# A change to a kernel

A Trainium2 kernel in raw Bass. Each change is traced through the code before it is run; then its result is given, and at the end why.

## The inputs

From the reference program:

~~~python
kernel_name = 'mk_lm_tower_d1_tok_ids768_r4_75cf07'
~~~

The reference program's inputs, by name, type and shape:

~~~text
x: int32 [4, 512]
L0_tok_row_emb_W: float32 [100, 96]
L0_tok_col_emb_W: float32 [200, 96]
L0_attn_norm1_w: float32 [192]
L0_attn_in_proj_W: float32 [192, 1025]
L0_attn_conv_w: float32 [640, 4]
L0_attn_conv_b: float32 [640]
L0_attn_dt_bias: float32 [1]
L0_attn_A_log: float32 [1]
L0_attn_D: float32 [1]
L0_attn_ssm_norm_w: float32 [384]
L0_attn_out_proj_W: float32 [384, 192]
L0_attn_norm2_w: float32 [192]
L0_attn_mlp_W1: float32 [192, 768]
L0_attn_mlp_W2: float32 [768, 192]
L0_ffn_Wg: float32 [192, 4]
L0_ffn_bg: float32 [4]
L0_ffn_W1: float32 [4, 192, 768]
L0_ffn_b1: float32 [4, 768]
L0_ffn_W2: float32 [4, 768, 192]
L0_ffn_b2: float32 [4, 192]
~~~

## The kernel

This version passes the check below. Parts that the changes do not touch are left out, as marked.

~~~python
from contextlib import ExitStack
import concourse.bass as bass
from concourse import mybir
F32 = mybir.dt.float32
BF16 = mybir.dt.bfloat16
F32R = mybir.dt.float32r
I32 = mybir.dt.int32
ALU = mybir.AluOpType
ACT = mybir.ActivationFunctionType
AX = mybir.AxisListType
P = 128
NB, S = 4, 512
TB = S // P
NT = NB * TB
D = 192
# ... lines 16 to 19 left out
DI = 2 * D
NS = 128
CT_X = DI // P
NCT = CT_X + 2
TAPS = 4
DF = 4 * D
HT = DF // P
NE = 4
# ... lines 28 to 30 left out
SLOTS = NT + NE - 1
EARLY = NT - TB - (NE - 1)
LATE = SLOTS - EARLY
# ... lines 34 to 36 left out
DT0 = 2 * DI + 2 * NS
COUNT0 = 32
DTC, XBC0 = DI, DI + 2
NW = XBC0 + DI + 2 * NS
def build(nc, a, out):
    with ExitStack() as ctx:
        def sb(name, shape, dt=F32):
            return ctx.enter_context(nc.sbuf_tensor(name, shape, dt))
        def sem(name):
            return ctx.enter_context(nc.semaphore(name))
        sorted_rows = nc.dram_tensor("sorted_rows", [DUMMY + P, ROW], F32, kind="Internal").ap()
        ps = ctx.enter_context(nc.psum_tensor("ps", [P, 8, 512], F32))
        ident = sb("ident", [P, P])
        upto = sb("upto", [P, 1, P])
        before = sb("before", [P, P])
        after = sb("after", [P, P])
        ones = sb("ones", [P, P])
# ... lines 54 to 69 left out
        m1r = sb("m1r", [P, 4, DF], F32R)
        stg0 = sb("stg0", [P, 2, DF])
        n2A = sb("n2A", [KA, 1])
        n2B = sb("n2B", [P, 1])
        m2 = sb("m2", [P, HT, D])
# ... lines 75 to 82 stand in the diff
        rstd2 = sb("rstd2", [P, NB, 2, TB])
        nmr = sb("nmr", [P, NT])
# ... lines 85 to 95 stand in the diff
            tok_i = early("tok_i", [NB, S], I32)
            count_i = early("count_i", [P, S], I32)
            count = early("count", [P, S])
            zeros = early("zeros", [NB, S])
# ... lines 100 to 108 left out
        with ExitStack() as first:
            winr = first.enter_context(nc.sbuf_tensor("winr", [P, 4, NW], F32R))
            uT = first.enter_context(nc.sbuf_tensor("uT", [P, 2, 3, S], F32R))
            empty = first.enter_context(nc.sbuf_tensor("empty", [P, ROW], F32))
        e1r = sb("e1r", [P, NE, 4, DF], F32R)
# ... lines 114 to 129 left out
        xchf = xch[:].rearrange("p a c s -> p (a c) s")
# ... lines 131 to 134 left out
        CE = (slot4(xchf, 0), slot4(xchf, 1))
        MT = (slot4(xchf, 2), slot4(xchf, 3))
        Bw = (slot4(xchf, 4), slot4(xchf, 5))
        junk = sb("junk", [P, DI], BF16)
        b1raw = stg0
        rawA = xchf.rearrange("p c s -> p (c s)")[:, 0:NW]
        rawB = xchf.rearrange("p c s -> p (c s)")[:, NW:2 * NW]
        wB = sb("wB", [P, 2, NB])
        state = sb("state", [P, NB, DI])
# ... lines 144 to 149 left out
        with ExitStack() as first:
            stg1 = first.enter_context(nc.sbuf_tensor("stg1", [P, 2, DF], F32))
        stg = (stg0, stg1)
        rT = sb("rT", [P, 3, S], F32R)
        x2T = state[:].rearrange("p b c -> p (b c)")[:, 0:2 * S].rearrange("p (a s) -> p a s", a=2)
        hT = xchf
# ... lines 156 to 180 left out
        eidf = sb("eidf", [P, LATE])
        addrf = sb("addrf", [P, LATE])
        toward = sb("toward", [P, LATE])
        padf = sb("padf", [P, NE])
# ... lines 185 to 201 stand in the diff
            z_psum z_copied xtok_psum xtok_copied dt_abs dt_exp dt_done av_ready seg_psum g_psum e_ready ce_ready
            mt_ready bw_ready y_psum st_psum st_done gated ssq_done ssqe_ready rr_ready gT_psum gT_copied
# ... lines 204 to 216 stand in the diff
            return ap1.rearrange("(o n) -> o n", o=1).to_broadcast([P, n])
        def z_steps(b, c):
            if b < NB - 1:
# ... lines 220 to 222 left out
        def _(sp):
            sp.dma_start(tok_i[:], a["x"]).then_inc(s["ld_x"], 16)
            sp.wait_ge(s["tab_zero"], 1)
            sp.dma_start(tab[0:NROW, 0, :], a["L0_tok_row_emb_W"]).then_inc(s["ld_tab"], 16)
            sp.dma_start(tab[:, 1, :], a["L0_tok_col_emb_W"][0:P, :]).then_inc(s["ld_tab"], 16)
            sp.dma_start(tab[0:NCOL - P, 2, :], a["L0_tok_col_emb_W"][P:NCOL, :]).then_inc(s["ld_tab"], 16)
            win = a["L0_attn_in_proj_W"]
            n1 = a["L0_attn_norm1_w"].rearrange("(p o) -> p o", o=1)
            for dst, norm, p0, k0, k1 in ((rawA, n1A, 0, 0, KA), (rawB, n1B, 0, KA, D), (rawB, n1B, KB, KA, D)):
                d = dst[p0:p0 + k1 - k0, :]
                sp.dma_start(d[:, 0:DI], win[k0:k1, 0:DI]).then_inc(s["ld_in"], 16)
                sp.dma_start(d[:, XBC0:NW], win[k0:k1, DI:DT0]).then_inc(s["ld_in"], 16)
                sp.dma_start(d[:, DTC:DTC + 1], win[k0:k1, DT0:DT0 + 1], allow_slow_non_contiguous=True).then_inc(s["ld_in"], 16)
                sp.dma_start(norm[p0:p0 + k1 - k0, :], n1[k0:k1, :]).then_inc(s["ld_in"], 16)
            sp.dma_start(convw[:], a["L0_attn_conv_w"].rearrange("(c p) k -> p c k", p=P)).then_inc(s["ld_conv"], 16)
            sp.dma_start(convb[:], a["L0_attn_conv_b"].rearrange("(c p) -> p c", p=P),
                         allow_slow_non_contiguous=True).then_inc(s["ld_conv"], 16)
            for i, n in enumerate(("L0_attn_dt_bias", "L0_attn_A_log", "L0_attn_D")):
                sp.dma_start(scal[:, i:i + 1], bc_rows(a[n], 1)).then_inc(s["ld_scal"], 16)
            sp.dma_start(wout[:], a["L0_attn_out_proj_W"].rearrange("(c p) d -> p c d", p=P)).then_inc(s["ld_out"], 16)
            sp.dma_start(ssmn[:], a["L0_attn_ssm_norm_w"].rearrange("(c p) -> p c", p=P),
                         allow_slow_non_contiguous=True).then_inc(s["ld_out"], 16)
            n2 = a["L0_attn_norm2_w"].rearrange("(p o) -> p o", o=1)
            def load_split(buf, w, signal):
                sp.dma_start(stg[buf][:, 0, :], w[0:KA, :]).then_inc(signal, 16)
                for p0 in (0, KB):
                    sp.dma_start(stg[buf][p0:p0 + KB, 1, :], w[KA:D, :]).then_inc(signal, 16)
            load_split(0, a["L0_attn_mlp_W1"], s["ld_m1"])
            sp.dma_start(n2A[:], n2[0:KA, :]).then_inc(s["ld_m1"], 16)
            for p0 in (0, KB):
                sp.dma_start(n2B[p0:p0 + KB, :], n2[KA:D, :]).then_inc(s["ld_m1"], 16)
            sp.dma_start(m2[:], a["L0_attn_mlp_W2"].rearrange("(c p) d -> p c d", p=P)).then_inc(s["ld_mlp"], 16)
# ... lines 255 to 261 stand in the diff
            b1 = a["L0_ffn_b1"].rearrange("(o e) h -> o e h", o=1)
            sp.wait_ge(s["m1_split"], 1)
            load_split(0, a["L0_ffn_W1"][1], s["ld_e1_even"])
            sp.wait_ge(s["e1_split"], 1)
# ... lines 266 to 277 stand in the diff
                for p0 in range(2):
                    sp.dma_start(b1raw[KB + p0:KB + p0 + 1], b1[:, 2 * i:2 * i + 2]).then_inc(s["ld_b1"], 16)
            def first_row(j):
                return sp.value_load(addr[0:1, bass.ds(j, 1)], min_val=0, max_val=DUMMY)
            def load_x2(j, par, early=False):
                if not early:
                    sp.wait_ge(s["xT_psum"], j - 1)
                sp.dma_start(slot_x[:, par, :], sorted_rows[bass.ds(first_row(j), P), 0:D]
                             ).then_inc(slot_loaded[par], 16)
            def load_h1(j, par, early=False):
                if not early:
                    sp.wait_ge(s["yo_ready"], j - 1)
                    sp.wait_ge(s["ids_ready"], j - 1)
                sp.dma_start(slot_h[:, par, :], sorted_rows[bass.ds(first_row(j), P), D:ROW]
# ... lines 292 to 300 left out
            for j in range(2, EARLY - 3):
                load_x2(j + 3, (j + 1) % 2)
                load_h1(j, j % 2)
                if j == 4:
                    sp.wait_ge(s["table_late"], 1)
                    sp.wait_ge(s["dummy_ready"], 16)
                    for e in range(NE):
                        pad = sp.value_load(padi[0:1, e:e + 1], min_val=0, max_val=DUMMY - P)
                        sp.dma_start(sorted_rows[bass.ds(pad, P), :], sorted_rows[DUMMY:DUMMY + P, :]
# ... lines 310 to 315 left out
            with sp.Fori((EARLY - 1) // 2, (SLOTS - 3) // 2) as i:
# ... lines 317 to 320 left out
            for j in range(SLOTS - 3, SLOTS):
                load_h1(j, j % 2)
        @block.gpsimd
        def _(pool):
            g = nc.gpsimd
            n = [0]
            def link(ins):
                n[0] += 1
                ins.then_inc(s["pool_seq"], 1)
                pool.wait_ge(s["pool_seq"], n[0])
# ... lines 331 to 335 left out
            g.tensor_copy(part[:], part_i[:])
            g.affine_select(out=pick[:], in_=pick[:], compare_op=ALU.is_equal, fill=0.0, base=0,
                            pattern=[[-1, NB], [0, P]], channel_multiplier=1).then_inc(s["consts"], 1)
# ... lines 339 to 344 stand in the diff
            link(g.memset(upto[:], 1.0))
            g.affine_select(out=ident[:], in_=ones[:], compare_op=ALU.is_equal, fill=0.0, base=0,
                            pattern=[[-1, P]], channel_multiplier=1)
            g.affine_select(out=before[:], in_=ones[:], compare_op=ALU.is_ge, fill=0.0, base=-1,
                            pattern=[[1, P]], channel_multiplier=-1)
            g.affine_select(out=after[:], in_=ones[:], compare_op=ALU.is_ge, fill=0.0, base=-1,
                            pattern=[[-1, P]], channel_multiplier=1)
            g.tensor_scalar(slotno[:, 0, :], count[:, 0:LATE], -1.0, None, ALU.add)
            g.tensor_scalar(starts[:, 0, :], count[:, 0:NT], float(P), -float(P), ALU.mult, ALU.add)
# ... lines 354 to 360 left out
            pool.wait_ge(s["ld_m1"], 6 * 16)
            g.tensor_scalar(stg0[:, 0, :], stg0[:, 0, :], n2A[:, 0:1], None, ALU.mult)
            link(g.tensor_scalar(stg0[:, 1, :], stg0[:, 1, :], n2B[:, 0:1], None, ALU.mult))
            def split(raw, dst):
                g.tensor_copy(dst[:, 0, :], raw[:, 0, :])
                link(g.tensor_copy(dst[:, 2, :], raw[:, 1, :]))
                g.tensor_tensor(dst[:, 1, :], raw[:, 0, :], dst[:, 0, :].bitcast(F32), ALU.subtract)
                return g.tensor_tensor(dst[0:KB, 3, :], raw[0:KB, 1, :], dst[0:KB, 2, :].bitcast(F32), ALU.subtract)
            split(stg0, m1r).then_inc(s["m1_split"], 1)
            pool.wait_ge(s["ld_out"], 32)
# ... lines 371 to 373 left out
            pool.wait_ge(s["ld_scal"], 48)
# ... lines 375 to 378 left out
            def split_expert(e):
                q = (e + 1) % 2
                pool.wait_ge(s[("ld_e1_even", "ld_e1_odd")[q]], 48 * (e // 2 + 1))
# ... lines 382 to 388 left out
                g.tensor_tensor(rn[:, q * NB:(q + 1) * NB], ssq2e[:, q * NB:(q + 1) * NB], mhalf[:, 0:NB],
                                ALU.pow).then_inc(s["rn_ready"], 1)
            def pow_second(q):
# ... lines 392 to 397 stand in the diff
                for r in range(q * NB, (q + 1) * NB):
                    g.indirect_dma_start(out=sorted_rows, out_offset=bass.IndirectOffsetOnAxis(posi[:, r:r + 1], 0),
                                         in_=row[:, r, :], in_offset=None
# ... lines 401 to 409 left out
            pow_res(2)
            pow_res(3)
            for q in range(TB):
# ... lines 413 to 418 stand in the diff
                pool.wait_ge(s["ids_ready"], j + 1)
                g.indirect_dma_start(out=out, out_offset=bass.IndirectOffsetOnAxis(ids[:, j % 2:j % 2 + 1], 0),
                                     in_=yo[:, j % 2, :], in_offset=None, bounds_check=last_token,
# ... lines 422 to 424 left out
            pool.wait_ge(stored[0], 16 * ((SLOTS + 1) // 2))
            pool.wait_ge(stored[1], 16 * (SLOTS // 2))
        @block.scalar
        def _(act):
            A = nc.scalar
            def fetch_table(func):
                A.activation(spare[:], mhalf[0:1, 0:1], func)
            def bc_copy(b):
# ... lines 433 to 435 left out
                A.copy(bcb[:, b % 2], ps[:, 2 * (b % 2):2 * (b % 2) + 2, :]).then_inc(s["bcb_ready"], 1)
            def h0_copy(n):
                act.wait_ge(s["h0_ready"], n + 1)
                A.copy(h0[:, 2 * n:2 * n + 2, :], ps[:, 4 + n % 2, 0:2 * D].rearrange("p (a d) -> p a d", a=2)
                       ).then_inc(s["h0_copied"], 1)
            bc_copy(0)
            act.wait_ge(s["ld_in"], 12 * 16)
            act.wait_ge(s["tokpos_ready"], 1)
            A.activation(winr[:, 0, :], rawA, ACT.Identity, scale=n1A[:, 0:1])
            A.activation(winr[:, 2, :], rawB, ACT.Identity, scale=n1B[:, 0:1]).then_inc(s["win_hi"], 1)
# ... lines 446 to 451 left out
            act.wait_ge(s["ld_conv"], 32)
            def tap(n):
# ... lines 454 to 456 left out
                A.activation(acc[:, n % 3, :], ps[:, n % 3, :], ACT.Identity, bias=convb[:, n % NCT:n % NCT + 1],
                             scale=convw[:, n % NCT, TAPS - 1:TAPS]).then_inc(s["tap_ready"], 1)
            def silu(n):
# ... lines 460 to 465 left out
                dst = xch[:, b % 2, c, :] if c < CT_X else (BT, CT)[c - CT_X][:, b * S:(b + 1) * S]
                A.activation(dst, acc[:, n % 3, :], ACT.Silu).then_inc(s["silu_done"], 1)
            def xtok(m):
                act.wait_ge(s["xtok_psum"], m + 1)
                bank = 5 + (m % 2 if m >= NT - TB else 0)
                A.copy(xB_tile(m), ps[:, bank, :]).then_inc(s["xtok_copied"], 1)
            def z_silu(m):
                act.wait_ge(s["z_psum"], m + 1)
                A.activation(zs[:, m, :], ps[:, 3 + m % 2, 0:DI], ACT.Silu)
                A.copy(dtr[:, m:m + 1], ps[:, 3 + m % 2, DTC:DTC + 1]).then_inc(s["z_copied"], 1)
            def u_hi(b):
# ... lines 477 to 479 left out
                A.copy(uT[:, b % 2, 0, :], ps[:, 6, :])
                A.copy(uT[0:KB, b % 2, 2, :], ps[0:KB, 7, :]).then_inc(s["uT_copied"], 1)
            def softplus():
                act.wait_ge(s["dt_abs"], 1)
                A.activation(dte[:], dta[:], ACT.Exp, scale=-1.0).then_inc(s["act_seq"], 1)
                A.activation(scal[:, 3:4], scal[:, 1:2], ACT.Exp).then_inc(s["act_seq"], 1)
                act.wait_ge(s["act_seq"], 2)
                A.activation(dtl[:], dte[:], ACT.Ln, bias=1.0).then_inc(s["dt_exp"], 1)
# ... lines 488 to 507 left out
            def decays(c):
                act.wait_ge(s["seg_psum"], 2 * c + 1)
                if c:
                    act.wait_ge(s["ce_ready"], c)
# ... lines 512 to 525 left out
            def keep_turned(k):
# ... lines 527 to 529 left out
                A.copy(zs[:, b * TB + c, :], ps[:, 7, 0:DI]).then_inc(s["gT_copied"], 1)
# ... lines 531 to 542 left out
            def square_res(q, t):
# ... lines 544 to 547 left out
                A.activation(junk2[:], res[:, q % 2, t, :], ACT.Square, accum_out=ssq2[:, r:r + 1]
# ... lines 549 to 563 left out
            def r_hi(q):
                act.wait_ge(s["rT_psum"], q + 1)
                if q:
                    act.wait_ge(s["w1_psum"], q * HT)
                else:
                    act.wait_ge(s["e1_split"], NE - 1)
                A.copy(rT[:, 0, :], ps[:, 2, :])
                A.copy(rT[0:KB, 2, :], ps[0:KB, 3, :]).then_inc(s["rT_copied"], 1)
            def x2_turned(q, bank=2):
# ... lines 573 to 577 left out
                A.copy(x2T[:, 0, :], ps[:, bank, :])
                A.copy(x2T[0:KB, 1, :], ps[0:KB, bank + 1, :]).then_inc(s["x2T_copied"], 1)
# ... lines 580 to 587 left out
            for q in range(TB):
                for n in range(q * HT, (q + 1) * HT):
                    if q and n % HT == HT - 1:
                        x2_turned(q - 1)
                    act.wait_ge(s["w1_psum"], n + 1)
                    if q and n % HT == 0:
                        act.wait_ge(s["w2_psum"], q * NB)
                    A.activation(hT[:, n % HT, :], ps[:, 4 + n % 2, :], ACT.Gelu).then_inc(s["gelu_done"], 1)
# ... lines 596 to 600 left out
                if q == 0:
                    for t in range(NB):
                        square_res(3, t)
                    act.wait_ge(s["ld_e1_even"], 48 * NE // 2)
                    A.copy(e1r[:, NE - 1, 0, :], stg0[:, 0, :])
                    A.copy(e1r[:, NE - 1, 2, :], stg0[:, 1, :]).then_inc(s["e1_last_hi"], 1)
                if q and q - 1 < NE // 2:
                    e = 2 * (q - 1)
                    act.wait_ge(s["ld_b1"], 32 * q)
# ... lines 610 to 615 stand in the diff
                A.copy(xTr[0:KB, par, 2, :], ps[0:KB, 0, P:2 * P])
                A.copy(xTr[0:KB, par, 3, :], ps[0:KB, 0, P:2 * P]).then_inc(s["xT_copied"], 1)
            def gelu(j, par):
# ... lines 619 to 627 stand in the diff
            act.wait_ge(s["h1_done"], NT)
            gelu(0, 0)
# ... lines 630 to 641 stand in the diff
            n = [0]
            def link(ins):
                n[0] += 1
                ins.then_inc(s["dve_seq"], 1)
                dve.wait_ge(s["dve_seq"], n[0])
# ... lines 647 to 652 left out
            dve.wait_ge(s["ld_x"], 16)
# ... lines 654 to 657 left out
            V.tensor_tensor_scan(scanned[:, 0, 1:S + 1], newl[:, 0, :], zeros[:], 0.0, ALU.add, ALU.add)
            link(V.tensor_tensor_scan(scanned[:, 1, 1:S + 1], newl[:, 1, :], zeros[:], 0.0, ALU.max, ALU.max))
            V.tensor_scalar(rc[:, 0, :], scanned[:, 0, 0:S], float(NROW - 1), None, ALU.min)
            link(V.scalar_tensor_tensor(newl[:, 0, :], count[0:NB, :], 1.0, scanned[:, 1, 0:S],
                                        ALU.subtract, ALU.subtract))
            V.tensor_scalar(rc[:, 1, :], newl[:, 0, :], float(NCOL - 1), None, ALU.min).then_inc(s["tokpos_ready"], 1)
            dve.wait_ge(s["ld_tab"], 48)
            link(V.tensor_copy(tabs[:, 0], tab[:]))
            link(V.tensor_tensor(tab[:], tab[:], tabs[:, 0], ALU.subtract))
            link(V.tensor_copy(tabs[:, 1], tab[:]))
            V.tensor_tensor(tabs[:, 2], tab[:], tabs[:, 1], ALU.subtract).then_inc(s["tabs_ready"], 1)
# ... lines 669 to 684 left out
            def first_stats(b):
                dve.wait_ge(s["h0_copied"], 2 * b + 2)
                norm_stats(h0, b, mv)
                v = mv[:, b * TB:(b + 1) * TB, 1]
                V.tensor_scalar(var2[:, b, 0, :], v, EPS, None, ALU.add)
                V.tensor_scalar(var2[:, b, 1, :], v, 1.0 + EPS, EPS * EPS, ALU.mult, ALU.add
                                ).then_inc(s["var_ready"], 1)
            def first_norm(b):
# ... lines 693 to 697 left out
                for t in range(TB):
                    m = b * TB + t
                    last = V.tensor_scalar(u[:, b % 2, t, :], h0[:, m, :], mv[:, m, 0:1], rstd2[:, b, 1, t:t + 1],
                                           ALU.subtract, ALU.mult)
# ... lines 702 to 717 left out
            def dt_in():
                dve.wait_ge(s["z_copied"], NT)
                dve.wait_ge(s["ld_scal"], 48)
# ... lines 721 to 741 left out
            V.scalar_tensor_tensor(winr[0:KB, 3, :], rawB[0:KB, :], n1B[0:KB, 0:1], winr[0:KB, 2, :].bitcast(F32),
                                   ALU.mult, ALU.subtract).then_inc(s["win_split"], 1)
# ... lines 744 to 766 left out
            def prepare_decays(c):
# ... lines 768 to 771 left out
                if c == 0:
                    mask.then_inc(s["ce_ready"], 1)
                    dve.wait_ge(s["ce_ready"], 1)
# ... lines 775 to 778 left out
                V.tensor_tensor(CE[q], CTg[:, :, c, :], E2[q], ALU.mult).then_inc(s["ce_ready"], 1)
            def prepare_mask(c):
                dve.wait_ge(s["g_psum"], c + 1)
# ... lines 782 to 788 left out
                V.tensor_tensor(MT[c % 2], MT0, d_diag[:].to_broadcast([P, NB, P]), ALU.add).then_inc(s["mt_ready"], 1)
# ... lines 790 to 800 left out
            def gate_and_state(c, b):
# ... lines 802 to 809 left out
                if c == 0:
                    V.tensor_copy(state[:, b, :], ps[:, 5 + b % 2, 0:DI]).then_inc(s["st_done"], 1)
                else:
                    V.scalar_tensor_tensor(state[:, b, :], state[:, b, :], E2[c % 2][:, b, P - 1:P],
                                           ps[:, 5 + b % 2, 0:DI], ALU.mult, ALU.add).then_inc(s["st_done"], 1)
            def gate_factors(c):
                dve.wait_ge(s["ssq_done"], (c + 1) * NB)
                v = lambda t: t[:].rearrange("p (b c) -> p b c", b=NB)[:, :, c]
                V.tensor_scalar(v(ssq_e), v(ssq), 1.0 / DI, EPS, ALU.mult, ALU.add).then_inc(s["ssqe_ready"], 1)
            def residual(q, t):
# ... lines 820 to 822 left out
                dve.wait_ge(s["out_psum"], r + 1)
                V.scalar_tensor_tensor(res[:, q % 2, t, :], ps[:, r % 2, 0:D], rr[:, m:m + 1],
                                       x1[q][:, t, :], ALU.mult, ALU.add).then_inc(s["res_ready"], 1)
# ... lines 826 to 850 left out
            def second_stats(q):
# ... lines 852 to 854 left out
                V.tensor_scalar(var_e[:, w], mv2[:, w, 1], EPS, None, ALU.add).then_inc(s["var2_ready"], 1)
# ... lines 856 to 903 left out
            def slot_table(early):
# ... lines 905 to 924 left out
                if not early:
                    link(V.tensor_scalar(toward[:], addrf[:], -1.0, float(DUMMY), ALU.mult, ALU.add))
                    link(V.tensor_tensor(toward[:], toward[:], begins[:, NE - 1, :], ALU.mult))
                    link(V.tensor_tensor(addrf[:], addrf[:], toward[:], ALU.add))
# ... lines 929 to 957 left out
            dve.wait_ge(s["ld_gate"], 48)
# ... lines 959 to 966 left out
            for q in range(TB):
# ... lines 968 to 979 left out
                if q == 0:
# ... lines 981 to 984 left out
                    V.tensor_tensor(e1r[:, NE - 1, 1, :], stg0[:, 0, :], e1r[:, NE - 1, 0, :].bitcast(F32),
                                    ALU.subtract)
                    V.tensor_tensor(e1r[0:KB, NE - 1, 3, :], stg0[0:KB, 1, :], e1r[0:KB, NE - 1, 2, :].bitcast(F32),
                                    ALU.subtract).then_inc(s["e1_last_split"], 1)
                if q and q - 1 < NE // 2:
                    dve.wait_ge(s["b1_hi"], q)
# ... lines 991 to 996 stand in the diff
                        place(q - 1)
                        if q == TB - 1:
                            first_slots(True)
# ... lines 1000 to 1002 left out
            V.memset(xTr[KB:KB + 2, :, 3, :].bitcast(F32), 1.0)
            def lo_rows(j, par):
                dve.wait_ge(s["xT_copied"], j + 1)
# ... lines 1006 to 1039 stand in the diff
                    slot_table(False)
# ... lines 1041 to 1053 stand in the diff
            def mm(o, l, r, start=True, stop=True):
                return T.matmul(o, l, r, start=start, stop=stop)
            def split_product(o, l, r):
                for n, (x, y) in enumerate(((0, 0), (0, 1), (1, 0), (2, 2), (3, 2))):
                    if len(l) < len(r):
                        x, y = y, x
                    last = mm(o, l[x], r[y], start=(n == 0), stop=(n == 4))
# ... lines 1061 to 1063 left out
            def bc_index(b):
# ... lines 1065 to 1067 left out
                mm(ps[:, 2 * q, :], pick[:, b, :], rc[:, 0, :])
                mm(ps[:, 2 * q + 1, :], pick[:, b, :], rc[:, 1, :]).then_inc(s["idx_bc_ready"], 1)
            def look_up(b):
                q = b % 2
                pe.wait_ge(s["onehot_ready"], b + 1)
                for p in range(2):
# ... lines 1074 to 1076 left out
                    for t in range(2):
                        w = slice((2 * p + t) * P, (2 * p + t + 1) * P)
                        o = ps[:, 4 + n % 2, t * D:(t + 1) * D]
                        for k in range(3):
                            mm(o[:, 0:DH], onehot[:, q, 0, w], tabs[:, k, 0, :], start=(k == 0), stop=(k == 2))
                        for i, (k, c) in enumerate((k, c) for k in range(3) for c in (1, 2)):
                            last = mm(o[:, DH:D], onehot[:, q, c, w], tabs[:, k, c, :], start=(i == 0), stop=(i == 5))
# ... lines 1084 to 1101 left out
            def xtok(b, t):
# ... lines 1103 to 1110 left out
                T.transpose(ps[:, bank, DI:S], BT[:, m * P:(m + 1) * P], ident[:]).then_inc(s["xtok_psum"], 1)
# ... lines 1112 to 1139 left out
            def seg(c):
# ... lines 1141 to 1143 left out
                mm(ps[:, 0, :], after[:], Av).then_inc(s["seg_psum"], 1)
                mm(ps[:, 1, :], ones[:], Av).then_inc(s["seg_psum"], 1)
            def bc(c):
# ... lines 1147 to 1151 left out
                last.then_inc(s["g_psum"], 1)
# ... lines 1153 to 1168 left out
            def out_proj(q, t):
# ... lines 1170 to 1176 left out
                last.then_inc(s["out_psum"], 1)
# ... lines 1178 to 1202 left out
            def mlp_down(q):
                pe.wait_ge(s["gelu_done"], (q + 1) * HT)
# ... lines 1205 to 1218 left out
            def gate(q):
# ... lines 1220 to 1224 left out
                for t in range(NB):
                    o = ps[:, gate_bank(q)[0], NE * t:NE * (t + 1)]
                    w = slice(t * P, (t + 1) * P)
                    mm(o, x2T[:, 0, w], wgA[:], stop=False)
                    last = mm(o, x2T[0:KB, 1, w], wgB[:], start=False)
                last.then_inc(s["gate_psum"], 1)
            def ranks(q):
                pe.wait_ge(s["f_ready"], q + 1)
                w = slice(q * NB, (q + 1) * NB)
# ... lines 1234 to 1236 left out
                mm(ps[:, gate_bank(q)[1], COUNT0:COUNT0 + NE], ones[:], G[:, (q + 1) * NB, :])
                mm(o, before[:], F[:, w, :].rearrange("p t e -> p (t e)"), stop=False)
                mm(o, ones[:], G[:, w, :].rearrange("p t e -> p (t e)"), start=False).then_inc(s["rank_psum"], 1)
            for c in range(TB):
                pe.wait_ge(s["mt_ready"], c + 1)
                pe.wait_ge(s["ce_ready"], c + 1)
# ... lines 1243 to 1246 left out
                for b in range(NB):
# ... lines 1248 to 1251 left out
                    last = mm(ps[:, 3 + b % 2, 0:DI], MT[c % 2][:, b, :], xB_tile(m)[:, 0:DI], stop=(c == 0))
                    if c:
                        pe.wait_ge(s["st_done"], NB * (c - 1) + b + 1)
                        last = mm(ps[:, 3 + b % 2, 0:DI], CE[c % 2][:, b, :], state[:, b, :], start=False)
# ... lines 1256 to 1259 left out
                    if c < TB - 1:
                        if k >= 2:
                            pe.wait_ge(s["st_done"], k - 1)
                        mm(ps[:, 5 + b % 2, 0:DI], Bw[c % 2][:, b, :], xB_tile(m)[:, 0:DI]).then_inc(s["st_psum"], 1)
# ... lines 1264 to 1277 left out
            pe.wait_ge(s["ld_gate"], 48)
            pe.wait_ge(s["ld_mlp"], 16)
            for q in range(TB):
# ... lines 1281 to 1284 left out
                if q + 1 < TB:
                    turn_res(q + 1)
                if q == 0:
# ... lines 1288 to 1294 stand in the diff
            pe.wait_ge(s["table_early"], 1)
            def turn(h, par, first=False):
                pe.wait_ge(slot_loaded[par], (h + 1) * 16)
                if not first:
                    pe.wait_ge(s["xT_split"], h * 2 + par)
                T.transpose(ps[:, 0, 0:P], slot_x[:, par, 0:KA], ident[:])
                T.transpose(ps[0:KB, 0, P:2 * P], slot_x[:, par, KA:D], ident[:]).then_inc(s["xT_psum"], 1)
            def up(j, par, e):
                pe.wait_ge(s["xT_split"], j + 1)
                for bank, c0, w in ((1 + 2 * par, 0, 512), (2 + 2 * par, 512, DF - 512)):
                    for n, (x, y, k) in enumerate(((0, 0, P), (1, 0, P), (0, 1, P), (2, 2, P), (3, 3, KB + 2))):
                        last = mm(ps[:, bank, 0:w], xTr[0:k, par, x, :],
                                  e1f[0:k, bass.ds(e * (4 * DF) + y * DF + c0, w)], start=(n == 0), stop=(n == 4))
                last.then_inc(s["hid_psum"], 1)
# ... lines 1309 to 1329 stand in the diff
            up(0, 0, expert(0))
            turn(0, 1)
            turn(1, 0)
# ... lines 1333 to 1336 left out
            turn_hidden(0, 0, True)
            gate(TB - 1)
            for j in range(PEELED):
                par = j % 2
# ... lines 1341 to 1356 stand in the diff
            turn_hidden(j + 1, 1)
            down(j, 0, expert(j))
            turn_hidden(j + 2, 0)
            down(j + 1, 1, expert(j + 1))
            down(j + 2, 0, expert(j + 2))
_INS = ["x", "L0_tok_row_emb_W", "L0_tok_col_emb_W", "L0_attn_norm1_w", "L0_attn_in_proj_W", "L0_attn_conv_w",
        "L0_attn_conv_b", "L0_attn_dt_bias", "L0_attn_A_log", "L0_attn_D", "L0_attn_ssm_norm_w",
        "L0_attn_out_proj_W", "L0_attn_norm2_w", "L0_attn_mlp_W1", "L0_attn_mlp_W2", "L0_ffn_Wg", "L0_ffn_bg",
        "L0_ffn_W1", "L0_ffn_b1", "L0_ffn_W2", "L0_ffn_b2"]
# ... lines 1366 to 1380 left out
~~~

## The check

Each version is built for the chip and then run in the instruction-level simulator with its race detector on. The run must end, and the outputs must be finite and agree with the reference within bounds. A version can fail by a data race, a semaphore race, a deadlock, NaN or inf, wrong values, a read of memory that it has not written, or a refusal by the build. The simulator fills memory that was never written with NaN and refuses most reads of bytes that still belong to an earlier tile.

## Change 1, to the kernel above

~~~diff
--- before.py
+++ after.py
@@ -75,8 +75,10 @@
         wgA = sb("wgA", [KA, NE])
         wgB = sb("wgB", [KB, NE])
         bg = sb("bg", [P, 1, NE])
-        e2b = sb("e2b", [1, NE * D])
-        h0 = sb("h0", [P, NT, D])
+        e2b = sb("e2b", [P, NE * D], F32R)
+        with ExitStack() as first:
+            h0 = first.enter_context(nc.sbuf_tensor("h0", [P, NT, D], F32))
+        hidT = sb("hidT", [P, 2, 2, DF], F32R)
         stats = sb("stats", [P, TB, 6])
         mv = sb("mv", [P, NT, 2])
         var2 = sb("var2", [P, NB, 2, TB])
@@ -85,11 +87,14 @@
         u = sb("u", [P, 2, TB, D])
         acc = sb("acc", [P, 3, S])
         xch = sb("xch", [P, 2, CT_X, S])
-        BC = sb("BC", [P, NE * HT * D])
-        BT = BC[:, 0:NT * P]
-        CT = BC[:, NT * P:2 * NT * P]
-        e2 = BC
-        zs = sb("zs", [P, NT, DI])
+        with ExitStack() as first:
+            BCz = first.enter_context(nc.sbuf_tensor("BCz", [P, 2 * NT * P + NT * DI], F32))
+        E2W = 2 * HT * D
+        e2 = sb("e2", [P, NE * E2W], F32R)
+        sb("e2_rest", [P, 2 * NT * P + NT * DI - NE * E2W])
+        BT = BCz[:, 0:NT * P]
+        CT = BCz[:, NT * P:2 * NT * P]
+        zs = BCz[:, 2 * NT * P:2 * NT * P + NT * DI].rearrange("p (t d) -> p t d", d=DI)
         with ExitStack() as first:
             def early(name, shape, dt=F32):
                 return first.enter_context(nc.sbuf_tensor(name, shape, dt))
@@ -185,17 +190,15 @@
         eid = sb("eid", [P, SLOTS + 1], I32)
         addr = sb("addr", [P, SLOTS + 1], I32)
         padi = sb("padi", [P, NE], I32)
-        h0f = h0[:].rearrange("p t d -> p (t d)")
         accf = acc[:].rearrange("p a s -> p (a s)")
         slot_x = accf[:, 0:2 * D].rearrange("p (a d) -> p a d", a=2)
         slot_h = accf[:, 2 * D:2 * D + 2 * (ROW - D)].rearrange("p (a d) -> p a d", a=2)
         yo = accf[:, 3 * S - 2 * D:3 * S].rearrange("p (a d) -> p a d", a=2)
         ids = sb("ids", [P, 2], I32)
         xTr = rT[:].rearrange("p a s -> p (a s)")[:, 0:8 * P].rearrange("p (a k t) -> p a k t", a=2, k=4)
-        hid = h0f[:, 0:2 * DF].rearrange("p (a d) -> p a d", a=2)
-        hidT = h0f[:, 2 * DF:4 * DF].rearrange("p (a d) -> p a d", a=2)
+        hid = xchf.rearrange("p c s -> p (c s)")[:, 0:2 * DF].rearrange("p (a d) -> p a d", a=2)
         junk2 = sb("junk2", [P, D], BF16)
-        names = """ld_x ld_tab ld_in ld_conv ld_scal ld_out ld_m1 ld_e1_odd ld_e1_even ld_b1 ld_mlp ld_gate ld_e2
+        names = """ld_x ld_tab ld_in ld_conv ld_scal ld_out ld_m1 ld_e1_odd ld_e1_even ld_b1 ld_mlp ld_gate ld_e2_even ld_e2_odd ld_b2 e2_split b2_hi b2_lo b2_split
             consts pool_seq dve_seq act_seq tab_zero win_hi win_split folded_out m1_split e1_split e1_last_hi e1_last_split b1_hi b1_lo b1_split
             ddiag_ready dummy_ready tokpos_ready tabs_ready idx_bc_ready bcb_ready onehot_ready h0_ready h0_copied
             var_ready rstd_ready u_ready uT_psum uT_copied uT_split xbc_psum tap_ready conv_done silu_done
@@ -204,13 +207,15 @@
             out_psum x1_ready res_ready ssq2_done ssq2e_ready rn_ready resn_ready rT_psum rT_copied rT_split
             w1_psum gelu_done w2_psum h1_done var2_ready r2_ready x2_ready x2T_psum x2T_copied gate_psum
             logit_ready f_ready rank_psum ranks_read pos_ready table_early table_late rows_early rows_late pads_ready loaded_even loaded_odd h1_even h1_odd
-            stored_even stored_odd ids_ready xT_psum xT_copied xT_split hid_psum hid_ready hidT_psum hidT_copied
+            stored_even stored_odd ids_ready xT_psum xT_copied xT_split hid_psum hid_ready hidT_psum hidT_hi hidT_split y_part
             y2_psum yo_ready""".split()
         s = {n: sem(n) for n in names}
         slot_loaded = (s["loaded_even"], s["loaded_odd"])
         h1_loaded = (s["h1_even"], s["h1_odd"])
         stored = (s["stored_even"], s["stored_odd"])
         block = ctx.enter_context(nc.Block())
+        def e2_parts(e):
+            return (t[:, e * E2W:(e + 1) * E2W].rearrange("p (c k d) -> p c k d", c=HT, k=2) for t in (BCz, e2))
         def gate_bank(q):
             return (0, 1) if q < TB - 1 else (7, 7)
         def bc_rows(ap1, n):
@@ -255,7 +260,6 @@
             sp.dma_start(wgA[:], a["L0_ffn_Wg"][0:KA, :]).then_inc(s["ld_gate"], 16)
             sp.dma_start(wgB[:], a["L0_ffn_Wg"][KA:D, :]).then_inc(s["ld_gate"], 16)
             sp.dma_start(bg[:, 0, :], bc_rows(a["L0_ffn_bg"], NE)).then_inc(s["ld_gate"], 16)
-            sp.dma_start(e2b[:], a["L0_ffn_b2"].rearrange("(o e) h -> o (e h)", o=1)).then_inc(s["ld_e2"], 16)
             sp.wait_ge(s["consts"], 2)
             sp.dma_start(sorted_rows[DUMMY:DUMMY + P, :], empty[:]).then_inc(s["dummy_ready"], 16)
             load_split(1, a["L0_ffn_W1"][0], s["ld_e1_odd"])
@@ -266,12 +270,17 @@
             load_split(1, a["L0_ffn_W1"][2], s["ld_e1_odd"])
             sp.wait_ge(s["e1_split"], 2)
             load_split(0, a["L0_ffn_W1"][3], s["ld_e1_even"])
-            sp.wait_ge(s["ce_ready"], TB)
-            sp.wait_ge(s["g_psum"], TB)
+            sp.wait_ge(s["out_psum"], NT)
             for e in range(NE):
-                sp.dma_start(e2[:, e * HT * D:(e + 1) * HT * D].rearrange("p (c d) -> p c d", c=HT),
-                             a["L0_ffn_W2"][e].rearrange("(c p) d -> p c d", p=P)).then_inc(s["ld_e2"], 16)
+                if e >= 2:
+                    sp.wait_ge(s["e2_split"], e - 1)
+                raw, _ = e2_parts(e)
+                sp.dma_start(raw[:, :, 1, :], a["L0_ffn_W2"][e].rearrange("(c p) d -> p c d", p=P)
+                             ).then_inc(s["ld_e2_odd" if e % 2 else "ld_e2_even"], 16)
             sp.wait_ge(s["e1_last_split"], 1)
+            b2 = a["L0_ffn_b2"].rearrange("(o e) h -> o (e h)", o=1)
+            for p0 in range(2):
+                sp.dma_start(stg0[p0:p0 + 1, 0, :], b2).then_inc(s["ld_b2"], 16)
             for i in range(NE // 2):
                 if i:
                     sp.wait_ge(s["b1_split"], i)
@@ -339,6 +348,7 @@
             g.memset(ones[:], 1.0)
             g.memset(mhalf[:], -0.5)
             g.memset(empty[:], 0.0)
+            g.memset(e2b[:].bitcast(F32), 0.0)
             for e in range(NE):
                 g.memset(region[:, 0, e:e + 1], float(e * REGION))
                 g.memset(firsts[:, 0, e:e + 1], float(NE - e))
@@ -392,6 +402,12 @@
                 pool.wait_ge(s["var2_ready"], q + 1)
                 g.tensor_tensor(r2[:, q * NB:(q + 1) * NB], var_e[:, q * NB:(q + 1) * NB], mhalf[:, 0:NB],
                                 ALU.pow).then_inc(s["r2_ready"], 1)
+            def split_second(e):
+                pool.wait_ge(s["ld_e2_odd" if e % 2 else "ld_e2_even"], 16 * (e // 2 + 1))
+                raw, w = e2_parts(e)
+                link(g.tensor_copy(w[:, :, 0, :], raw[:, :, 1, :]))
+                g.tensor_tensor(w[:, :, 1, :], raw[:, :, 1, :], w[:, :, 0, :].bitcast(F32), ALU.subtract
+                                ).then_inc(s["e2_split"], 1)
             def scatter(q):
                 pool.wait_ge(s["pos_ready"], q + 1)
                 pool.wait_ge(s["x2_ready"], q + 1)
@@ -413,6 +429,9 @@
                 if q:
                     scatter(q - 1)
                 pow_second(q)
+                if q < NE // 2:
+                    for e in (2 * q, 2 * q + 1):
+                        split_second(e)
             last_token = pool.to_reg(NB * S - 1)
             for j in range(SLOTS):
                 pool.wait_ge(s["yo_ready"], j + 1)
@@ -610,6 +629,11 @@
                     A.copy(e1r[KB:KB + 2, e:e + 2, 3, :], b1raw[KB:KB + 2]).then_inc(s["b1_hi"], 1)
                     act.wait_ge(s["b1_lo"], q)
                     A.copy(e1r[KB:KB + 1, e:e + 2, 3, :], b1raw[KB:KB + 1]).then_inc(s["b1_split"], 1)
+                if q == 1:
+                    act.wait_ge(s["ld_b2"], 32)
+                    A.copy(e2b[0:2, :], stg0[0:2, 0, :]).then_inc(s["b2_hi"], 1)
+                    act.wait_ge(s["b2_lo"], 1)
+                    A.copy(e2b[0:1, :], stg0[0:1, 0, :]).then_inc(s["b2_split"], 1)
             def turn(j, par):
                 act.wait_ge(s["xT_psum"], j + 1)
                 A.copy(xTr[:, par, 0, :], ps[:, 0, 0:P])
@@ -619,9 +643,15 @@
                 act.wait_ge(s["hid_psum"], j + 1)
                 A.activation(hid[:, par, :], ps[:, 1 + 2 * par:3 + 2 * par, :].rearrange("p a s -> p (a s)")[:, 0:DF],
                              ACT.Gelu).then_inc(s["hid_ready"], 1)
-            def step(j, par):
+            def hidden_hi(j, par, first=False):
+                act.wait_ge(s["hidT_psum"], j + 1)
+                if not first:
+                    act.wait_ge(s["y2_psum"], j - 1)
+                A.copy(hidT[:, par, 0, :], ps[:, 5:7, :].rearrange("p a s -> p (a s)")[:, 0:DF]
+                       ).then_inc(s["hidT_hi"], 1)
+            def step(j, par, first=False):
                 turn(j + 3, 1 - par)
-                act.wait_ge(s["hidT_psum"], j + 1)
+                hidden_hi(j + 1, 1 - par, first)
                 gelu(j + 2, par)
             turn(0, 0)
             turn(1, 1)
@@ -630,12 +660,15 @@
             turn(2, 0)
             gelu(1, 1)
             x2_turned(TB - 1, 5)
+            hidden_hi(0, 0, True)
             for j in range(PEELED):
-                step(j, j % 2)
+                step(j, j % 2, j == 0)
             with act.Fori(PEELED // 2, (SLOTS - 3) // 2) as i:
                 for par in range(2):
                     step(i * 2 + par, par)
+            hidden_hi(SLOTS - 2, 1)
             gelu(SLOTS - 1, 0)
+            hidden_hi(SLOTS - 1, 0)
         @block.vector
         def _(dve):
             V = nc.vector
@@ -991,6 +1024,10 @@
                     b1part = e1r[KB:KB + 2, 2 * (q - 1):2 * q, 3, :]
                     V.tensor_tensor(b1part, b1raw[KB:KB + 2], b1part.bitcast(F32), ALU.subtract
                                     ).then_inc(s["b1_lo"], 1)
+                if q == 1:
+                    dve.wait_ge(s["b2_hi"], 1)
+                    V.tensor_tensor(e2b[0:2, :], stg0[0:2, 0, :], e2b[0:2, :].bitcast(F32), ALU.subtract
+                                    ).then_inc(s["b2_lo"], 1)
                 for t in range(NB):
                     if q and t == 1:
                         read_ranks(q - 1)
@@ -1006,34 +1043,36 @@
                 V.tensor_tensor(xTr[:, par, 1, :], ps[:, 0, 0:P], xTr[:, par, 0, :].bitcast(F32), ALU.subtract)
                 V.tensor_tensor(xTr[KB:P, par, 2, :], ps[0:KB, 0, P:2 * P], xTr[0:KB, par, 2, :].bitcast(F32),
                                 ALU.subtract).then_inc(s["xT_split"], 1)
-            def turn_hidden(j, par, first=False):
-                dve.wait_ge(s["hidT_psum"], j + 1)
-                if not first:
-                    dve.wait_ge(s["y2_psum"], j - 1)
-                V.tensor_copy(hidT[:, par, :], ps[:, 5:7, :].rearrange("p a s -> p (a s)")[:, 0:DF]
-                              ).then_inc(s["hidT_copied"], 1)
-            def add_h1(h, par, first=False):
+            def hidden_lo(j, par):
+                dve.wait_ge(s["hidT_hi"], j + 1)
+                V.tensor_tensor(hidT[:, par, 1, :], ps[:, 5:7, :].rearrange("p a s -> p (a s)")[:, 0:DF],
+                                hidT[:, par, 0, :].bitcast(F32), ALU.subtract).then_inc(s["hidT_split"], 1)
+            def add_h1(j, h, par, first=False):
                 dve.wait_ge(h1_loaded[par], (h + 1) * 16)
                 if not first:
                     dve.wait_ge(stored[par], h * 16)
                 V.tensor_copy(ids[:, par:par + 1], slot_h[:, par, D:D + 1]).then_inc(s["ids_ready"], 1)
-                dve.wait_ge(s["y2_psum"], h * 2 + par + 1)
-                V.tensor_tensor(yo[:, par, :], ps[:, 7, 0:D], slot_h[:, par, 0:D], ALU.add
-                                ).then_inc(s["yo_ready"], 1)
+                dve.wait_ge(s["y2_psum"], j + 1)
+                V.tensor_tensor(yo[:, par, :], ps[:, 7, D:2 * D], slot_h[:, par, 0:D], ALU.add
+                                ).then_inc(s["y_part"], 1)
+                dve.wait_ge(s["y_part"], j + 1)
+                V.tensor_tensor(yo[:, par, :], ps[:, 7, 0:D], yo[:, par, :], ALU.add).then_inc(s["yo_ready"], 1)
             lo_rows(0, 0)
             second_norm(TB - 1)
             lo_rows(1, 1)
             lo_rows(2, 0)
-            turn_hidden(0, 0, True)
+            hidden_lo(0, 0)
             choose(TB - 1)
             for j in range(PEELED):
-                turn_hidden(j + 1, (j + 1) % 2, j == 0)
-                if j == 0:
+                if j:
+                    lo_rows(j + 3, (j + 1) % 2)
+                    hidden_lo(j + 1, (j + 1) % 2)
+                else:
                     read_ranks(TB - 1)
-                lo_rows(j + 3, (j + 1) % 2)
-                if j == 0:
+                    lo_rows(3, 1)
+                    hidden_lo(1, 1)
                     place(TB - 1)
-                add_h1(j // 2, j % 2, j < 2)
+                add_h1(j, j // 2, j % 2, j < 2)
                 if j == 0:
                     first_slots(False)
                 if j == 1:
@@ -1041,13 +1080,13 @@
             with dve.Fori(PEELED // 2, (SLOTS - 3) // 2) as i:
                 for par in range(2):
                     j = i * 2 + par
-                    turn_hidden(j + 1, 1 - par)
                     lo_rows(j + 3, 1 - par)
-                    add_h1(i, par)
+                    hidden_lo(j + 1, 1 - par)
+                    add_h1(j, i, par)
             for j in range(SLOTS - 3, SLOTS):
                 if j + 1 < SLOTS:
-                    turn_hidden(j + 1, (j + 1) % 2)
-                add_h1(j // 2, j % 2)
+                    hidden_lo(j + 1, (j + 1) % 2)
+                add_h1(j, j // 2, j % 2)
         @block.tensor
         def _(pe):
             T = nc.tensor
@@ -1288,7 +1327,8 @@
                     for t in range(NB):
                         out_proj(3, t)
                 mlp_down(q)
-            pe.wait_ge(s["ld_e2"], 16 * (NE + 1))
+            pe.wait_ge(s["e2_split"], NE)
+            pe.wait_ge(s["b2_split"], 1)
             pe.wait_ge(s["b1_split"], NE // 2)
             pe.wait_ge(s["e1_split"], NE - 1)
             pe.wait_ge(s["e1_last_split"], 1)
@@ -1309,21 +1349,25 @@
             def turn_hidden(j, par, first=False):
                 pe.wait_ge(s["hid_ready"], j + 1)
                 if not first:
-                    pe.wait_ge(s["hidT_copied"], j)
+                    pe.wait_ge(s["hidT_split"], j)
                 for c in range(HT):
                     last = T.transpose(ps[:, 5 + c // 4, (c % 4) * P:(c % 4 + 1) * P],
                                        hid[:, par, c * P:(c + 1) * P], ident[:])
                 last.then_inc(s["hidT_psum"], 1)
             def down(j, par, e, first=False):
-                pe.wait_ge(s["hidT_copied"], j + 1)
+                pe.wait_ge(s["hidT_split"], j + 1)
                 if first:
                     pe.wait_ge(s["ranks_read"], TB)
                 else:
                     pe.wait_ge(s["yo_ready"], j)
                 for c in range(HT):
-                    mm(ps[:, 7, 0:D], hidT[:, par, c * P:(c + 1) * P], e2[:, bass.ds(e * (HT * D) + c * D, D)],
+                    w = slice(c * P, (c + 1) * P)
+                    mm(ps[:, 7, 0:2 * D], hidT[:, par, 0, w], e2[:, bass.ds(e * E2W + c * 2 * D, 2 * D)],
                        start=(c == 0), stop=False)
-                mm(ps[:, 7, 0:D], ones[0:1, :], e2b[:, bass.ds(e * D, D)], start=False).then_inc(s["y2_psum"], 1)
+                    mm(ps[:, 7, 0:D], hidT[:, par, 1, w], e2[:, bass.ds(e * E2W + c * 2 * D, D)],
+                       start=False, stop=False)
+                mm(ps[:, 7, 0:D], ones[:].bitcast(F32R), e2b[:, bass.ds(e * D, D)], start=False
+                   ).then_inc(s["y2_psum"], 1)
             def expert(j):
                 return pe.value_load(eid[0:1, bass.ds(j, 1)], min_val=0, max_val=NE - 1)
             turn(0, 0, True)
@@ -1341,16 +1385,16 @@
                 up(j + 2, par, expert(j + 2))
                 if j == 0:
                     ranks(TB - 1)
+                turn((j + 3) // 2, 1 - par)
                 turn_hidden(j + 1, 1 - par)
-                turn((j + 3) // 2, 1 - par)
                 down(j, par, expert(j), j == 0)
             pe.wait_ge(s["table_late"], 1)
             with pe.Fori(PEELED // 2, (SLOTS - 3) // 2) as i:
                 for par in range(2):
                     j = i * 2 + par
                     up(j + 2, par, expert(j + 2))
+                    turn(i + 1 + par, 1 - par)
                     turn_hidden(j + 1, 1 - par)
-                    turn(i + 1 + par, 1 - par)
                     down(j, par, expert(j))
             j = SLOTS - 3
             up(j + 2, 0, expert(j + 2))
~~~

### Trace

1. Hunks in order.
- Allocation: `e2b` goes from `[1, 768]` F32 to `[P, 768]` F32R. `h0` is released and `hidT [P,2,2,768]` F32R follows it. `BCz` is released and `e2` plus `e2_rest` follow it. `BT`, `CT`, `zs` become views of `BCz`.
- Views: `hid` moves to `xchf`. Semaphores `ld_e2_even/odd`, `ld_b2`, `e2_split`, `b2_hi/lo/split`, `hidT_hi/split`, `y_part` appear; `ld_e2` and `hidT_copied` go.
- SP: the e2 loads wait on `out_psum`, and b2 goes to `stg0` rows 0 and 1.
- Pool: memset of `e2b`, and `split_second`.
- ACT: b2 copies and `hidden_hi`.
- DVE: b2 low part, `hidden_lo`, and `add_h1` in two adds.
- PE: new waits, a wider `down` in bank 7, and `turn` ahead of `turn_hidden`.

2. Sizes. h0 is 16*192 = 3072 floats and hidT is 2*2*768 = 3072, so they coincide. BCz is 4096 + 6144 = 10240. E2W = 2*6*192 = 2304, so e2 is 9216 and the rest is 1024, again 10240. Formerly BC 4608 + zs 6144 = 10752. `e2b` reserved 3072 bytes per partition before and still does. SBUF use falls by 2 KiB.

3. Can an e2 load overwrite live `BT`, `CT` or `zs`? Experts cover 0:2304, 2304:4608, 4608:6912 and 6912:9216, so zs is hit from expert 1. SP has `sp.wait_ge(s["out_psum"], NT)`. The sixteenth increment is the last `out_proj(3, t)`, and matmuls complete in program order. PE had waited on `ce_ready` and `mt_ready` for every c, so the CTg reads are behind it. `keep_turned` overwrites zs on ACT with `gT_copied`, after the gated values were used. The body of `out_proj` is left out, but its signal follows its reads.

4. `split_second`, by hand. e=0 waits even 16; e=1 odd 16; e=2 even 32; e=3 odd 32. SP issues e=2 only after `e2_split` 1 and e=3 after 2, so two DMAs never share a pending count. Raw lands at k=1, the copy goes to k=0 under `link`, and then `w[:, :, 1, :] = raw - w0` runs exactly in place, element on element. The link matters because the subtract reads what the copy has just written on the same engine; here the wait exists. All 2304 columns of each expert are last written through `e2`.

5. Does the SP queue now deadlock? SP at e=2 needs `e2_split` 1, hence Pool q=0 past `pow_second(0)`, hence `var2_ready` 1. DVE at q=1 waits on `b1_hi`, which needs `ld_b1`, issued after the e2 loads. So `second_stats(0)` must precede q=1 on DVE. Its call is left out (lines 1000 to 1002 or nearby). Yet `second_norm(TB - 1)` stands directly after the loop apart from the memset of `xTr` and `lo_rows`, and needs the stats of q=3 after that trip's h1 work. The same loop body then does q=0 in trip 0. `w2_psum` for q=0 needs ACT's q=0 Gelus, and `ld_e1_even` 96 was issued before the new SP wait. `out_proj(3, t)` precedes `mlp_down(0)` on PE. No cycle is seen.

6. b2. SP waits for `e1_last_split`, so stg0 is free, then loads rows 0 and 1, 32 in all. ACT and DVE at q=1 take b1 first, then b2, in the same order. ACT writes hi to rows 0:2, DVE replaces both with lo, and ACT rewrites row 0 with hi. Rows 2 to 127 are zero from Pool's memset. `ones` over K=128 then sums hi + lo. Pool's memset lies before its later `e2_split`, which SP awaits before loading b2. The b1 DMAs touch rows 64 and 65 only.

7. `hid` lies over hT chunks 0 to 2. Is `mlp_down(3)` finished? ACT waits `h1_done` NT before `gelu(0, 0)`, and those results depend on `w2_psum`. `hidT` over h0 comes later still: `hidden_hi(0)` follows that wait. The old hid overwrote h0 at the same point.

8. Steady trip j. PE: `up(j+2)` needs xT_split j+3; `turn` for tile j+3 needs the same; `turn_hidden(j+1)` needs hid_ready j+2 and hidT_split j+1; `down(j)` needs hidT_split j+1 and yo_ready j. ACT: turn j+3, `hidden_hi(j+1)` on hidT_psum j+2 and y2_psum j, then `gelu(j+2)`. DVE: `lo_rows(j+3)`, `hidden_lo(j+1)` on hidT_hi j+2, `add_h1(j)`. All three share one order. hidT for j+1 reuses the half read by down(j-1), and y2_psum j proves that read over. `gelu(j+2)` overwrites hid of j, whose transpose is covered by hidT_psum j+2.

9. Trip 0. DVE does `read_ranks(3)` first; PE issues `ranks(3)` after `up(2)`, and `choose(3)` came before. Then turn(3), hidden 1, place, add. `down(0)` waits ranks_read 4, so bank 7 is free. The x2T use of banks 5 and 6 is read by ACT before `hidden_hi(0)`; PE's part is in left-out lines and unchanged.

10. Tail, SLOTS = 19. The Fori ends with j=15: hi of 16, gelu 17. Then hi 17 (y2_psum 16), gelu 18, hi 18 (y2_psum 17). PE: up 18, turn_hidden 17, down 16, turn_hidden 18, down 17, down 18. DVE: lo 17, add 16, lo 18, add 17, add 18. Every count is reached.

11. Bank collisions. Banks 5 and 6: PE, then ACT, then DVE by `hidT_psum`, `hidT_hi`, `hidT_split`. Bank 7: DVE reads after y2_psum j+1, and PE returns only on yo_ready j+1.

12. Arithmetic of `down`. The 384-column product gives hi*w_hi in 0:D and hi*w_lo in D:2D, and fits one bank at 1536 bytes. c=0 with start clears the bank; the hidden-low product adds to 0:D, where bits are set. Largest index: 3*2304 + 5*384 + 384 = 9216. No matmul that writes columns D:2D carries stop=True. The Trainium skill's PSUM page says last_mm has no observable effect, so the data are sound; whether a builder check objects is not shown.

13. `add_h1` reads one PSUM tensor per add, respecting the single-PSUM-input limit. The `yo` read-after-write is fenced by `y_part` j+1. SP reloads slot_h on yo_ready, after both adds.

14. `ones[:].bitcast(F32R)` is 1.0, exact under rounding; the kernel already memsets xTr's ones through an F32 view of F32R memory. Pool, ACT and DVE write F32R elsewhere likewise.

15. Weighing: no ordering or value fault was found. The riskiest new access is the e2 DMA over zs, closed by `sp.wait_ge(s["out_psum"], NT)`. Residual doubt lies in the unstopped half of bank 7, the bitcast of `ones`, and the unseen position of `second_stats`. The forecast is a pass.

Verdict before the run: it passes the check (chance of passing: 77 in 100).

### Result

The version passed the check.

## Why change 1 passed

A near version failed with a semaphore race:

~~~text
SemaphoreRace: SP (I-108) increments semaphore 113:ld_e2_odd from 16 to 32 and is not ordered after Pool (I-736)'s wait for it >= 16, which can be met by SP (I-105) (incremented it to 16) and also by this update: on hardware the wait may pass after either.
~~~

From that version to this one:

~~~diff
--- before.py
+++ after.py
@@ -273,9 +273,9 @@
             sp.wait_ge(s["out_psum"], NT)
             for e in range(NE):
+                if e >= 2:
+                    sp.wait_ge(s["e2_split"], e - 1)
                 raw, _ = e2_parts(e)
                 sp.dma_start(raw[:, :, 1, :], a["L0_ffn_W2"][e].rearrange("(c p) d -> p c d", p=P)
                              ).then_inc(s["ld_e2_odd" if e % 2 else "ld_e2_even"], 16)
-                if e == 1:
-                    sp.wait_ge(s["e2_split"], 1)
             sp.wait_ge(s["e1_last_split"], 1)
             b2 = a["L0_ffn_b2"].rearrange("(o e) h -> o (e h)", o=1)
~~~

The fragile place is the raw expert load on SP paired with Pool's `split_second`. Each parity semaphore serves two experts: `ld_e2_odd` reaches 16 for expert 1 and 32 for expert 3. Pool's wait for expert 1 is `>= 16`, so expert 3's increments must be ordered after that wait, or after expert 1's increments that it counts.

The line that secures this is `sp.wait_ge(s["e2_split"], e - 1)` under `if e >= 2`. Expert 3 waits for `e2_split` 2, which Pool raises at the end of `split_second(1)`, after its odd wait for 16. Expert 2 waits for `e2_split` 1, raised after Pool's even wait for 16.

The near version waited once, after expert 1, for `e2_split` 1. That ordered expert 2 but left expert 3 free to be issued while Pool could still stand at expert 1's wait. The message names this: SP (I-108) takes `ld_e2_odd` from 16 to 32, unordered with Pool (I-736)'s wait for 16.

The rule comes from the message: a wait must not be one that can also be met by a later update ordered neither after the wait nor after the updates that it counts. The Trainium skill's DMA page gives the chip's reason: a DMA's sixteen increments arrive engine by engine, so two DMAs in flight on one semaphore can fill each other's count. No chip run is shown.

The trace in hindsight. The forecast was right. Step 4 decided it: it gave the waits as even 16, odd 16, even 32, odd 32, and tied expert 3's issue to `e2_split` 2.

Step 5 overstates one point: "So `second_stats(0)` must precede q=1 on DVE". The chain through `b1_hi` by itself asks only that it precede the wait for `b1_hi` inside that trip. The step also rested on the left-out call of `second_stats`. Step 3 leaned on the left-out body of `out_proj`, and step 9 on left-out PE lines.

The pass settles, for the check, the doubts listed in step 15: the half of bank 7 without a stop, the bitcast of `ones`, and the position of `second_stats`. It settles nothing about the chip.

To carry over. When DMAs alternate over two semaphores, check for each reuse that the issuing queue first waits on something the consumer raises after passing its previous wait on that same semaphore, or on the increments which that wait counts. A single wait for the first consumer step orders only the first reuse.
